# A change to a kernel

A Trainium2 kernel in Tile for eight cores. Each change is traced through the code before it is run; then its result is given, and at the end why.

## The inputs

From the reference program:

~~~python
kernel_name = 'mk_xattn_ffn_d2_seqx_r4_952b55'
~~~

The reference program's inputs, by name, type and shape, before any split over the cores:

~~~text
x: bfloat16 [8, 256, 256]
ctx_1024: bfloat16 [8, 256, 256]
L0_ffn_w_gate: bfloat16 [768, 256]
L0_ffn_w_up: bfloat16 [768, 256]
L0_ffn_w_down: bfloat16 [256, 768]
L1_xattn_Wq: bfloat16 [256, 256]
L1_xattn_bq: bfloat16 [256]
L1_xattn_Wk: bfloat16 [256, 256]
L1_xattn_bk: bfloat16 [256]
L1_xattn_Wv: bfloat16 [256, 256]
L1_xattn_bv: bfloat16 [256]
L1_xattn_Wo: bfloat16 [256, 256]
L1_xattn_bo: bfloat16 [256]
L1_ffn_W1: bfloat16 [8, 256, 512]
L1_ffn_b1: bfloat16 [8, 512]
L1_ffn_W2: bfloat16 [8, 512, 256]
L1_ffn_b2: bfloat16 [8, 256]
L1_ffn_Wr: bfloat16 [256, 8]
L1_ffn_br: bfloat16 [8]
~~~

## The kernel

This version passes the check below. Parts that the changes do not touch are left out, as marked.

~~~python
from concourse import mybir
import numpy as np
import ml_dtypes
BF = mybir.dt.bfloat16
F = mybir.dt.float32
I16 = mybir.dt.int16
I32 = mybir.dt.int32
U16 = mybir.dt.uint16
ALU = mybir.AluOpType
AX = mybir.AxisListType
ACT = mybir.ActivationFunctionType
CORES = ("core_a", "core_b", "hbm")
QMAX = 32767.0
NEG = -1.0e30
BOUND2 = 57600.0
def input_shard_spec():
    return {
        "x": (CORES, None, None),
        "ctx_1024": (CORES, None, None),
        "L0_ffn_w_gate": (CORES, None),
        "L0_ffn_w_up": (CORES, None),
        "L0_ffn_w_down": (CORES, None),
    }
def _mask():
    m = np.full((32, 32), NEG, np.float32)
    for s in range(2):
        for q in range(16):
            for k in range(q + 1):
                m[s * 16 + q, s * 16 + k] = 0.0
    return np.tile(m, (4, 8)).astype(ml_dtypes.bfloat16)
def _consts(nc):
    ident = nc.inline_tensor(np.eye(128, dtype=np.float32).astype(ml_dtypes.bfloat16), name="c_ident")
    identf = nc.inline_tensor(np.eye(128, dtype=np.float32), name="c_identf")
    mask = nc.inline_tensor(_mask(), name="c_mask")
    sel = np.zeros((2, 2, 128), np.float32)
    sel[0, 0] = 1
    sel[1, 1] = 1
    sel = nc.inline_tensor(sel, name="c_sel")
    blk = nc.inline_tensor(np.repeat(np.eye(4, dtype=np.float32), 32, axis=0).astype(ml_dtypes.bfloat16), name="c_blk")
    desc = nc.inline_tensor(np.tile(np.arange(8, 0, -1, dtype=np.float32), (128, 2)), name="c_desc")
    return ident, identf, mask, sel, desc, blk
def kernel(tc, ins, outs):
    nc = tc.nc
    out = outs[0]
    mm = nc.tensor.matmul
    V = nc.vector
    A = nc.scalar
    P = nc.gpsimd
    x, ctx = ins["x"], ins["ctx_1024"]
    c_ident, c_identf, c_mask, c_sel, c_desc, c_blk = _consts(nc)
    E = mybir.EngineType
# ... lines 52 to 57 left out
    ):
        def sb(shape, dt, name):
            return sp.tile(shape, dt, name=name)
        def ps2(dt=F):
            return pp2.tile([128, 2, 512 if dt is F else 1024], dt, name="w2b", tag="w2b")
        def ps1(dt=F):
            return pp1.tile([128, 512 if dt is F else 1024], dt, name="w1b", tag="w1b")
        xt = sb([128, 2, 256], BF, "xt")
        ct = sb([128, 2, 272], BF, "ct")
        ident = sb([128, 128], BF, "ident")
# ... lines 68 to 70 left out
        identf = sb([128, 128], F, "identf")
        sel = sb([2, 2, 128], F, "sel")
        desc = sb([128, 2, 8], F, "desc")
        blk = sb([128, 4], BF, "blk")
# ... lines 75 to 80 left out
        b1 = sb([32, 128], BF, "b1")
        b2 = sb([8, 256], BF, "b2")
        w1 = sb([128, 8, 2, 512], BF, "w1")
        w2 = sb([128, 8, 4, 256], BF, "w2")
        ones = sb([128, 512], BF, "ones")
        mhalf = sb([128, 2, 1], F, "mhalf")
        xn0 = sb([128, 2, 272], BF, "xn0")
# ... lines 88 to 98 left out
        V.memset(gst[:], 0.0)
        def load(eng, dst, src):
            eng.dma_start(out=dst, in_=src)
        S = nc.sync
# ... lines 103 to 105 left out
        load(A, wraw[:, 0], ins["L0_ffn_w_up"][:, :])
        load(S, wraw[:, 1], ins["L0_ffn_w_gate"][:, :])
        load(S, wraw[0:96, 2], ins["L0_ffn_w_down"].rearrange("o (q c) -> q o c", q=3))
        load(S, mask[:], c_mask[:])
        for i in range(4):
            base = (i % 2) * 128 + (i // 2) * 64
            load(S, vA[:, :, i, 0:16], ctx[0, base : base + 64, :].rearrange("(g s) (h d) -> (s h) g d", s=8, d=16))
        for n, nm in enumerate(("Wq", "Wk", "Wv", "Wo")):
            load(S, wx[:, n], ins["L1_xattn_" + nm].rearrange("(t p) c -> p t c", p=128))
        load(S, identf[:], c_identf[:])
        load(S, sel[:], c_sel[:])
        load(S, blk[:], c_blk[:])
        for n, nm in enumerate(("bq", "bk")):
            load(S, bst[:, n], ins["L1_xattn_" + nm].rearrange("(o c) -> o c", o=1))
        for n, nm in enumerate(("bv", "bo")):
            load(S, bvo[:, n], ins["L1_xattn_" + nm].rearrange("(o c) -> o c", o=1))
        load(S, desc[:].rearrange("p a b -> p (a b)"), c_desc[:])
        load(S, wr[:], ins["L1_ffn_Wr"].rearrange("(k p) e -> p k e", p=128))
        load(S, br[:], ins["L1_ffn_br"].rearrange("(o c) -> o c", o=1))
        load(S, b1[:], ins["L1_ffn_b1"].rearrange("e (k f) -> (e k) f", f=128))
        load(S, b2[:], ins["L1_ffn_b2"][:, :])
        for h in range(2):
            load(S, w1[:, 4 * h : 4 * h + 4].rearrange("p e k f -> p (e k) f"), ins["L1_ffn_W1"][4 * h : 4 * h + 4].rearrange("e (k p) f -> p (e k) f", p=128))
            load(S, w2[:, 4 * h : 4 * h + 4].rearrange("p e k f -> p (e k) f"), ins["L1_ffn_W2"][4 * h : 4 * h + 4].rearrange("e (k p) f -> p (e k) f", p=128))
        gu_all = sb([128, 4, 8, 96], BF, "gu_all")
        dn_all = sb([128, 6, 8, 32], BF, "dn_all")
        evs = [sb([2, 8, 1], F, f"ev{r}") for r in range(4)]
# ... lines 133 to 137 left out
        ) as cc:
            def bcast(dst, src, sem, pat):
                cc.remote_dma_broadcast_einops(dst, src, remote_sem=cc.sems[sem], repeat=pat)
                cc.wait_inc(cc.sems[sem], 16, acquire=[dst])
            def warm(n):
                w = ps1()
                for _ in range(n):
                    mm(w[:, 0:256], lhsT=ident[:], rhs=ones[:, 0:256], start=True, stop=True)
            def stats(src, tag):
                st = sb([128, 2, 6], F, "st" + tag)
                mv = sb([128, 2, 2], F, "mv" + tag)
                rs = sb([128, 2, 1], F, "rs" + tag)
                for t in range(2):
                    V.bn_stats(st[:, t], src[:, t])
                for t in range(2):
                    V.bn_aggr(mv[:, t], st[:, t])
                V.tensor_scalar(rs[:], mv[:, :, 1:2], 1e-5, None, ALU.add)
                P.tensor_tensor(rs[:], rs[:], mhalf[:], ALU.pow)
                return mv, rs
            def head_transpose(src, dst, engs):
                w = ps2()
                wv = w[:].rearrange("p b (h s) -> p (b h) s", s=64)
                for h in range(16):
                    for i in range(4):
                        mm(
                            wv[32 * i : 32 * i + 32, h],
                            lhsT=src[:, i % 2, 16 * h : 16 * h + 32],
                            rhs=ident[:, 64 * (i // 2) : 64 * (i // 2) + 64],
                            start=True, stop=True, tile_position=(0, 32 * i),
                        )
                for b, eng in enumerate(engs):
                    o = dst[:, :, 8 * b : 8 * b + 8].rearrange("p s h -> p h s")
                    if eng is V:
                        V.tensor_copy(o, wv[:, 8 * b : 8 * b + 8])
                    else:
                        A.copy(o, wv[:, 8 * b : 8 * b + 8])
            def transpose_tok(src, w):
                for k in range(2):
                    for t in range(2):
                        nc.tensor.transpose(w[:, 256 * k + 128 * t : 256 * k + 128 * t + 128], src[:, t, 128 * k : 128 * k + 128], ident[:])
            kT = sb([128, 64, 16], BF, "kT")
            qT = sb([128, 64, 16], BF, "qT")
            cT = sb([128, 2, 256], BF, "cT")
            head_transpose(ct, kT, (A, A))
            w = ps1(BF)
            transpose_tok(ct, w)
            A.copy(cT[:].rearrange("p k s -> p (k s)"), w[:, 0:512])
            mv0, rs0 = stats(xt[:], "0")
            wv3 = wraw[:].rearrange("p m (b k) -> p (m b) k", k=32)
            am = sb([96, 24], F, "am")
            V.tensor_reduce(am[:], wv3, AX.X, ALU.max, apply_absolute_value=True)
            for t in range(2):
                V.tensor_scalar(xn0[:, t, 0:256], xt[:, t], mv0[:, t, 0:1], rs0[:, t], ALU.subtract, ALU.mult)
            ws = sb([96, 24], F, "ws")
            V.tensor_scalar(ws[:], am[:], 1.0 / 7.0, 1e-12, ALU.mult, ALU.max)
            wri = sb([96, 24], F, "wri")
            V.reciprocal(wri[:], ws[:])
            wq = sb([96, 24, 32], F, "wq")
            P.tensor_tensor(wq[:], wv3, wri[:].unsqueeze(2).to_broadcast([96, 24, 32]), ALU.mult)
            P.memset(wqT[:], 0.0)
            head_transpose(xn0, qT, (V, A))
            PT = sb([128, 4, 8, 32], BF, "PT")
            nmx = sb([128, 4, 8], BF, "nmx")
            pe = sb([128, 4, 8, 32], BF, "pe")
            sps = [ps1() for _ in range(4)]
            wi = sb([96, 24, 32], I16, "wi")
            wc = sb([96, 24, 32], F, "wc")
            wd = sb([96, 24, 32], BF, "wd")
            def scores(i):
                s = sps[i]
                for j in range(4):
                    mm(
                        s[32 * j : 32 * j + 32, 0:256],
                        lhsT=ident[32 * i : 32 * i + 32, 32 * i : 32 * i + 32],
                        rhs=mask[32 * i : 32 * i + 32, :],
                        start=True, stop=False, tile_position=(32 * i, 32 * j), skip_group_check=True,
                    )
                for g in range(8):
                    for j in range(4):
                        cols = slice(g * 8 + 2 * j, g * 8 + 2 * j + 2)
                        mm(
                            s[32 * j : 32 * j + 32, 32 * g : 32 * g + 32],
                            lhsT=qT[32 * i : 32 * i + 16, cols, :].rearrange("p s h -> p (s h)"),
                            rhs=kT[32 * i : 32 * i + 16, cols, :].rearrange("p s h -> p (s h)"),
                            start=False, stop=False, tile_position=(32 * i, 32 * j), skip_group_check=True,
                        )
                V.tensor_reduce(nmx[:, i], s[:, 0:256].rearrange("p (g k) -> p g k", k=32), AX.X, ALU.max, negate=True)
            def soft(i):
                s = sps[i]
                mm(
                    s[:, 0:256].rearrange("p (g k) -> p g k", k=32), lhsT=ident[:],
                    rhs=nmx[:, i].unsqueeze(2).to_broadcast([128, 8, 32]), start=False, stop=True, skip_group_check=True,
                )
                A.activation(pe[:, i].rearrange("p g k -> p (g k)"), s[:, 0:256], ACT.Exp, scale=0.25)
            def ptrans(i):
                V.transpose(PT[:, i].rearrange("p g k -> p (g k)"), pe[:, i].rearrange("p g k -> p (g k)"))
            def av(i):
                for g in range(8):
                    for j in range(4):
                        mm(
                            ops[j // 2][32 * i : 32 * i + 32, j % 2, 32 * g : 32 * g + 32],
                            lhsT=vA[32 * j : 32 * j + 32, g, i, :],
                            rhs=PT[32 * j : 32 * j + 32, i, g, :],
                            start=True, stop=True, tile_position=(32 * j, 32 * i),
                        )
# ... lines 243 to 263 left out
            wT = sb([128, 3, 2, 96], BF, "wT")
            wTp = ps1(BF)
            for m in range(3):
                for k in range(2):
                    nc.tensor.transpose(wTp[:, (2 * m + k) * 96 : (2 * m + k) * 96 + 96], wdv[:, m, k], ident[0:96, 0:96])
            oT = sb([128, 16, 8, 4, 2], BF, "oT")
            for j in range(4):
                src = ops[j // 2][:, j % 2, 0:256].rearrange("p (g s q) -> p g s q", g=8, s=2)
                dst = oT[:, :, :, j, :].rearrange("p q g s -> p g s q")
                if j % 2:
                    A.copy(dst, src)
                else:
                    V.tensor_copy(dst, src)
            A.copy(wT[:].rearrange("p m k i -> p (m k i)"), wTp[:, 0:576])
            bcast(gu_all[:], wT[:, 0:2].rearrange("p m k i -> p (m k) i"), 0, "R p k i -> S p k R i")
            bcast(dn_all[:], wT[:, 2].rearrange("p k (q o) -> p (k q) o", q=3), 1, "R p k i -> S p k R i")
# ... lines 280 to 283 left out
            for b in range(2):
                at = ps1()
                atv = at[:, 0:272].rearrange("p (q t d) -> p q t d", q=8, t=2)
                for q in range(8 * b, 8 * b + 8):
                    for ih in range(2):
                        mm(
                            atv[64 * ih : 64 * ih + 64, q % 8],
                            lhsT=oT[:, q].rearrange("p g j s -> p (g j s)"),
                            rhs=ident[:, 64 * ih : 64 * ih + 64].rearrange("p (t d) -> p t d", t=2)[:, :, 0:17],
                            start=True, stop=True, tile_position=(0, 64 * ih),
                        )
                V.reciprocal(rden[:, b], atv[:, :, :, 16])
                V.tensor_tensor(x1v[:, b], atv[:, :, :, 0:16], rden[:, b].unsqueeze(3).to_broadcast([128, 8, 2, 16]), ALU.mult)
            for t in range(2):
                V.tensor_tensor(x1[:, t], x1[:, t], xt[:, t], ALU.add)
            wvoT = sb([128, 2, 2, 256], BF, "wvoT")
            b1T = sb([128, 32], F, "b1T")
            KT = sb([128, 4, 256], BF, "KT")
            bcol = sb([128, 2, 4], F, "bcol")
            bvT = sb([128, 2], BF, "bvT")
            bob = sb([128, 256], F, "bob")
            k2m = sb([4, 1], F, "k2m")
            def prep_w(n):
                w = ps1(BF)
                transpose_tok(wx[:, n], w)
                if n < 2:
                    A.copy(wqT[:, n, :, :, 0:16], w[:, 0:512].rearrange("p (k h d) -> p k h d", k=2, d=16))
                else:
                    A.copy(wvoT[:, n - 2], w[:, 0:512].rearrange("p (k c) -> p k c", k=2))
            def prep_bias():
                w = ps1()
                for n in range(2):
                    for hg in range(4):
                        mm(w[:, 4 * n + hg : 4 * n + hg + 1], lhsT=bqk[:, n, 4 * hg : 4 * hg + 4].rearrange("p h d -> p (h d)"), rhs=ones[0:1, 0:1], start=True, stop=True)
                for k in range(2):
                    mm(w[:, 8 + k : 9 + k], lhsT=bvo[0:1, 0, 128 * k : 128 * k + 128], rhs=ones[0:1, 0:1], start=True, stop=True)
                A.copy(bcol[:].rearrange("p n g -> p (n g)"), w[:, 0:8])
                A.copy(bvT[:], w[:, 8:10])
            def proj(dst_ps, n, src, hg):
                o = dst_ps[:, 256 * (hg % 2) : 256 * (hg % 2) + 256]
                for k in range(2):
                    mm(o, lhsT=wqT[:, n, k, 4 * hg : 4 * hg + 4].rearrange("p h d -> p (h d)"), rhs=src[:, k], start=(k == 0), stop=(k == 1))
                return o
            def prep_kv():
                for hp in range(2):
                    w = ps1()
                    o = [proj(w, 1, cT, hg) for hg in (2 * hp, 2 * hp + 1)]
                    for b in range(2):
                        hg = 2 * hp + b
                        A.activation(KT[:, hg], o[b], ACT.Identity, bias=bcol[:, 1, hg : hg + 1])
                w = ps1()
                for t in range(2):
                    for k in range(2):
                        mm(w[:, 256 * t : 256 * t + 256], lhsT=cT[:, k, 128 * t : 128 * t + 128], rhs=wvoT[:, 0, k], start=(k == 0), stop=(k == 1))
                A.copy(V1[:, :, :, 0:16], w[:].rearrange("p (t h d) -> p t h d", t=2, d=16))
            def prep_o():
                prep_w(3)
                w = ps1(BF)
                nc.tensor.transpose(w[:, 0:32], b1[:], ident[0:32, 0:32])
                A.copy(b1T[:], w[:, 0:32])
                w = ps1()
                mm(w[:, 0:256], lhsT=ones[0:1, 0:128], rhs=bvo[:, 1], start=True, stop=False)
                for k in range(2):
                    mm(w[:, 0:256], lhsT=bvT[:, k : k + 1].to_broadcast([128, 128]), rhs=wvoT[:, 1, k], start=False, stop=(k == 1))
                A.copy(bob[:], w[:, 0:256])
            def norm2(src, dst, tag):
                sq = sb([128, 4, 256], BF, "sq" + tag)
                V.tensor_tensor(sq[:], src[:], src[:], ALU.mult)
                w = ps2()
                for b in range(2):
                    mm(w[0:4, b], lhsT=blk[:], rhs=sq[:, 2 * b : 2 * b + 2].rearrange("p g s -> p (g s)"), start=True, stop=True)
                V.tensor_reduce(dst[:], w[0:4].rearrange("p b f -> p (b f)"), AX.X, ALU.max)
            prep_bias()
            prep_w(1)
            prep_w(2)
            prep_w(0)
            prep_kv()
            def send_max(loc, n, r):
                tp = ps2()
                nc.tensor.transpose(tp[0:n, 0, 0:128], loc[:], identf[:])
                V.tensor_reduce(gst[0:n, r : r + 1], tp[0:n, 0, 0:128], AX.X, ALU.max)
                bcast(evs[r][:], gst[:, r : r + 1], 2 + r, "R p f -> S p R f")
            def recv_max(n, r, floor):
                gp = ps2()
                for f in range(n):
                    mm(gp[:, 0, 8 * f : 8 * f + 8], lhsT=sel[:, f], rhs=evs[r][:].rearrange("p r f -> p (r f)"), start=True, stop=True)
                u = sb([128, n], F, f"gu{r}")
                inv = sb([128, n], F, f"gi{r}")
                junk = sb([128, 8 * n], F, f"gj{r}")
                for f in reversed(range(n)):
                    V.tensor_scalar(junk[:, 8 * f : 8 * f + 8], gp[:, 0, 8 * f : 8 * f + 8], 1.0 / QMAX, floor, ALU.mult, ALU.max, accum_out=u[:, f : f + 1])
                V.reciprocal(inv[:], u[:])
                return u, inv
            def floor_over(s, tag):
                f = sb([128, 1], F, "fl" + tag)
                V.reciprocal(f[:], s)
                V.tensor_scalar(f[:], f[:], 1e-12, None, ALU.mult)
                return f[:]
# ... lines 382 to 388 left out
            lj = sb([128, 2], F, "lj0")
            V.tensor_tensor_reduce(lj[:], am1[:], rs1[:].rearrange("p t o -> p (t o)"), 1.0, 0.0, ALU.mult, ALU.max, accum_out=lm[:])
            send_max(lm, 1, 0)
            xn1 = sb([128, 2, 256], F, "xn1")
            for t in range(2):
                V.tensor_scalar(xn1[:, t], yc[:, t], rs1[:, t], None, ALU.mult)
            xp = ps1()
            for t in range(2):
                for k in range(2):
                    nc.tensor.transpose(xp[:, 256 * k + 128 * t : 256 * k + 128 * t + 128], xn1[:, t, 128 * k : 128 * k + 128], identf[:])
            norm2(KT, k2m, "k")
            prep_o()
            s1, i1 = recv_max(1, 0, 1e-12)
            xi = sb([128, 2, 256], I16, "xi")
            xq = sb([128, 2, 256], BF, "xq")
            V.tensor_scalar(xi[:, 0], xp[:, 0:256], i1[:], None, ALU.mult)
            A.activation(xi[:, 1], xp[:, 256:512], ACT.Copy, scale=i1[:])
            for k in range(2):
                V.tensor_copy(xq[:, k], xi[:, k])
            fl2 = floor_over(s1[:], "2")
            guv = gu_all[:].rearrange("p (m k) r i -> p m k (r i)", m=2)
            p01 = [[ps1(), ps1()] for _ in range(2)]
            p2 = ps2()
            def piece(m, p):
                return p01[p][m][:] if p < 2 else p2[:, m]
            lp = sb([128, 2, 3], F, "lp")
            for p in range(3):
                for m in range(2):
# ... lines 417 to 419 left out
                    if p < 2:
                        V.tensor_reduce(lp[:, m, p : p + 1], piece(m, p), AX.X, ALU.max, apply_absolute_value=True)
            for m in range(2):
                V.tensor_reduce(lp[:, m, 2:3], piece(m, 2), AX.X, ALU.max, apply_absolute_value=True)
            lg = sb([128, 2], F, "lg")
            V.tensor_reduce(lg[:], lp[:], AX.X, ALU.max)
            send_max(lg, 2, 1)
            u2, i2 = recv_max(2, 1, fl2)
            nu = sb([128, 3, 512], I16, "nu")
            ng = sb([128, 3, 512], I16, "ng")
            th = sb([128, 3, 512], F, "th")
# ... lines 431 to 456 left out
            for p in range(3):
                if p == 1:
                    A.activation(nf[:, p], ff[:, p], ACT.Copy, scale=i3[:])
                else:
                    V.tensor_scalar(nf[:, p], ff[:, p], i3[:], None, ALU.mult)
                V.tensor_tensor(ff[:, p], nf[:, p], nu[:, p], ALU.mult)
                V.tensor_reduce(l4[:, p : p + 1], ff[:, p], AX.X, ALU.max, apply_absolute_value=True)
            l4m = sb([128, 1], F, "l4m")
            V.tensor_reduce(l4m[:], l4[:], AX.X, ALU.max)
            warm(16)
            send_max(l4m, 1, 3)
            r4 = sb([128, 1], F, "r4")
            V.scalar_tensor_tensor(r4[:], u3[:], r3[:], s2[:, 0:1], ALU.mult, ALU.mult)
            fl4 = floor_over(r4[:], "4")
            warm(12)
            u4, i4 = recv_max(1, 3, fl4)
            no = sb([128, 3, 512], I16, "no")
            nob = sb([128, 6, 256], BF, "nob")
            V.tensor_scalar(no[:, 0], ff[:, 0], i4[:], None, ALU.mult)
            A.activation(no[:, 1], ff[:, 1], ACT.Copy, scale=i4[:])
            V.tensor_copy(nob[:, 0:2], no[:, 0].rearrange("p (c s) -> p c s", c=2))
            V.tensor_scalar(no[:, 2], ff[:, 2], i4[:], None, ALU.mult)
            V.tensor_copy(nob[:, 2:4], no[:, 1].rearrange("p (c s) -> p c s", c=2))
            V.tensor_copy(nob[:, 4:6], no[:, 2].rearrange("p (c s) -> p c s", c=2))
# ... lines 481 to 491 left out
            xn2 = sb([128, 2, 256], BF, "xn2")
            mv2, rs2 = stats(x2[:], "2")
            x2b = sb([128, 2, 256], F, "x2b")
            for t in range(2):
                V.tensor_tensor(x2b[:, t], x2[:, t], bob[:], ALU.add)
            for t in range(2):
                V.tensor_scalar(xn2[:, t], x2[:, t], mv2[:, t, 0:1], rs2[:, t], ALU.subtract, ALU.mult)
            xT2 = sb([128, 2, 256], BF, "xT2")
            w = ps1(BF)
            transpose_tok(xn2, w)
            A.copy(xT2[:, 0], w[:, 0:256])
            V.tensor_copy(xT2[:, 1], w[:, 256:512])
            Qa = sb([128, 4, 256], BF, "Qa")
            for hp in range(2):
                w = ps1()
                o = [proj(w, 0, xT2, hg) for hg in (2 * hp, 2 * hp + 1)]
                V.tensor_scalar(Qa[:, 2 * hp], o[0], bcol[:, 0, 2 * hp : 2 * hp + 1], None, ALU.add)
                A.activation(Qa[:, 2 * hp + 1], o[1], ACT.Identity, bias=bcol[:, 0, 2 * hp + 1 : 2 * hp + 2])
            On = sb([128, 2, 256], BF, "On")
            rcd = sb([128, 2, 16], F, "rcd")
            q2m = sb([4, 1], F, "q2m")
            flag = sb([1, 1], I32, "flag")
            nd = [ps1(), ps1()]
            ndv = [n_[:, 0:272].rearrange("p (t h d) -> p t h d", t=2, d=17) for n_ in nd]
            tiles = {}
            def st(n):
                hg, hp = n // 2, n % 2
                s = ps2()
                for kt in range(2):
                    for h4 in (2 * hp, 2 * hp + 1):
                        mm(
                            s[:, h4 % 2, 256 * kt : 256 * kt + 256],
                            lhsT=KT[32 * h4 : 32 * h4 + 32, hg, 128 * kt : 128 * kt + 128],
                            rhs=Qa[32 * h4 : 32 * h4 + 32, hg, :],
                            start=True, stop=True, tile_position=(32 * h4, 0),
                        )
                px = rp.tile([128, 2, 2, 256], BF, name="pexp")
                A.activation(px[:].rearrange("p b k q -> p b (k q)"), s[:], ACT.Exp, scale=0.25)
                tiles[n] = px
            def pv(n):
                px = tiles.pop(n)
                for b in range(2):
                    for qt in range(2):
                        for kt in range(2):
                            mm(
                                ndv[n // 4][:, qt, (2 * n + b) % 8], lhsT=px[:, b, kt, 128 * qt : 128 * qt + 128],
                                rhs=V1[:, kt, 2 * n + b], start=(kt == 0), stop=(kt == 1),
                            )
            def normalize(half):
                hs = slice(8 * half, 8 * half + 8)
                for t in range(2):
                    V.reciprocal(rcd[:, t, hs], ndv[half][:, t, :, 16])
                    V.tensor_tensor(
                        On[:, t, 128 * half : 128 * half + 128].rearrange("p (h d) -> p h d", d=16), ndv[half][:, t, :, 0:16],
                        rcd[:, t, hs].unsqueeze(2).to_broadcast([128, 8, 16]), ALU.mult,
                    )
            def run(lo, hi):
                st(lo)
                for n in range(lo, hi):
                    if n + 1 < hi:
                        st(n + 1)
                    pv(n)
            def true_max():
                ngm = sb([128, 4, 2, 4, 32], BF, "ngm")
                P.memset(ngm[:], 0.0)
                for hg in range(4):
                    for hp in range(2):
                        s = ps2()
                        for h4 in (2 * hp, 2 * hp + 1):
                            for qt in range(2):
                                mm(
                                    s[:, h4 % 2, 256 * qt : 256 * qt + 256],
                                    lhsT=Qa[32 * h4 : 32 * h4 + 16, hg, 128 * qt : 128 * qt + 128],
                                    rhs=KT[32 * h4 : 32 * h4 + 16, hg, :],
                                    start=True, stop=True, tile_position=(32 * h4, 0),
                                )
                        V.tensor_reduce(
                            ngm[:, hg, :, 2 * hp : 2 * hp + 2, 16].rearrange("p q h -> p h q"),
                            s[:].rearrange("p b (q k) -> p b q k", q=2), AX.X, ALU.max, negate=True,
                        )
                    mp = ps1()
                    for qt in range(2):
                        mm(mp[:, 128 * qt : 128 * qt + 128], lhsT=ngm[:, hg, qt].rearrange("p h d -> p (h d)"), rhs=ident[:], start=True, stop=True)
                    V.tensor_tensor(Qa[:, hg], mp[:, 0:256], Qa[:, hg], ALU.add)
            norm2(Qa, q2m, "q")
            run(0, 2)
            fp = ps1()
            mm(fp[0:1, 0:1], lhsT=q2m[:], rhs=k2m[:], start=True, stop=True)
            V.tensor_scalar(flag[:], fp[0:1, 0:1], BOUND2, None, ALU.is_gt)
            run(2, 6)
            fv = nc.values_load(flag[0:1, 0:1], engines=[E.PE, E.DVE, E.Activation, E.Pool])
            with tc.If(fv != 0):
                true_max()
                run(0, 6)
            normalize(0)
            run(6, 8)
            normalize(1)
            OT = sb([128, 2, 256], BF, "OT")
            op = ps2()
            for k in range(2):
                w = ps1(BF)
                for t in range(2):
                    nc.tensor.transpose(w[:, 128 * t : 128 * t + 128], On[:, t, 128 * k : 128 * k + 128], ident[:])
                A.copy(OT[:, k], w[:, 0:256])
            for k in range(2):
                for t in range(2):
                    mm(op[:, t, 0:256], lhsT=OT[:, k, 128 * t : 128 * t + 128], rhs=wvoT[:, 1, k], start=(k == 0), stop=(k == 1))
            x3 = sb([128, 2, 256], F, "x3")
            for t in range(2):
                V.tensor_tensor(x3[:, t], op[:, t, 0:256], x2b[:, t], ALU.add)
            warm(14)
            xn3 = sb([128, 2, 256], BF, "xn3")
            mv3, rs3 = stats(x3[:], "3")
            for t in range(2):
                V.tensor_scalar(xn3[:, t], x3[:, t], mv3[:, t, 0:1], rs3[:, t], ALU.subtract, ALU.mult)
            xT3 = sb([128, 2, 256], BF, "xT3")
            w = ps1(BF)
            transpose_tok(xn3, w)
            A.copy(xT3[:, 0], w[:, 0:256])
            V.tensor_copy(xT3[:, 1], w[:, 256:512])
            hTs = [sb([128, 4, 256], BF, f"hT{e}") for e in range(8)]
            oh = sb([128, 2, 8], F, "oh")
            acc = sb([128, 2, 256], F, "acc")
            mine = sb([128, 2, 256], BF, "mine")
            ohb = sb([128, 2, 8], BF, "ohb")
            ohT = sb([8, 256], BF, "ohT")
            def router():
                rlp = ps1()
                rl = rlp[:, 0:16].rearrange("p (t e) -> p t e", t=2)
                for t in range(2):
                    mm(rl[:, t], lhsT=ones[0:1, 0:128], rhs=br[:], start=True, stop=False)
                    for k in range(2):
                        mm(rl[:, t], lhsT=xT3[:, k, 128 * t : 128 * t + 128], rhs=wr[:, k], start=False, stop=(k == 1))
                return rl
            def pick(rl):
                lmx = sb([128, 2, 1], F, "lmx")
                V.tensor_reduce(lmx[:], rl, AX.X, ALU.max)
                key = sb([128, 2, 8], F, "key")
                V.tensor_tensor(key[:], rl, lmx[:].to_broadcast([128, 2, 8]), ALU.is_equal)
                V.tensor_tensor(key[:], key[:], desc[:], ALU.mult)
                V.tensor_reduce(lmx[:], key[:], AX.X, ALU.max)
                V.tensor_tensor(oh[:], key[:], lmx[:].to_broadcast([128, 2, 8]), ALU.is_equal)
                V.tensor_copy(ohb[:], oh[:])
            def bias2():
                w = ps1(BF)
                for t in range(2):
                    nc.tensor.transpose(w[0:8, 128 * t : 128 * t + 128], ohb[:, t], ident[:])
                V.tensor_copy(ohT[:], w[0:8, 0:256])
            def bias2b():
                yb = ps1()
                for t in range(2):
                    mm(yb[:, 256 * t : 256 * t + 256], lhsT=ohT[:, 128 * t : 128 * t + 128], rhs=b2[:], start=True, stop=True)
                for t in range(2):
                    V.tensor_tensor(acc[:, t], yb[:, 256 * t : 256 * t + 256], x3[:, t], ALU.add)
            def up(e, nv):
                hpz = ps2()
                hvs = [hpz[:, f // 2, 256 * (f % 2) : 256 * (f % 2) + 256] for f in range(4)]
                for f in range(4):
                    for k in range(2):
                        mm(hvs[f], lhsT=w1[:, e, k, 128 * f : 128 * f + 128], rhs=xT3[:, k], start=(k == 0), stop=(k == 1))
                for f in range(4):
                    hv = hvs[f]
                    bias = b1T[:, 4 * e + f : 4 * e + f + 1]
                    if f < 4 - nv:
                        A.activation(hTs[e][:, f], hv, ACT.Relu, bias=bias)
                    else:
                        V.tensor_scalar(hTs[e][:, f], hv, bias, 0.0, ALU.add, ALU.max)
            def down(e, t):
                y = ps1()
                for f in range(4):
                    mm(y[:, 0:256], lhsT=hTs[e][:, f, 128 * t : 128 * t + 128], rhs=w2[:, e, f], start=(f == 0), stop=(f == 3))
                V.scalar_tensor_tensor((mine if e == 7 else acc)[:, t], y[:, 0:256], oh[:, t, e : e + 1], acc[:, t], ALU.mult, ALU.add)
            def emit(t):
                bcast(every[t][:], mine[:, t], 6 + t, "R p f -> S p R f")
                nc.sync.dma_start(out=out[:, 128 * t : 128 * t + 128, :].rearrange("r p c -> p r c"), in_=every[t][:])
            rl = router()
            up(0, 1)
            pick(rl)
            up(1, 1)
            bias2()
            up(2, 1)
            bias2b()
            for e in range(3, 8):
                down(e - 3, 0)
                up(e, 1)
            for e in range(5, 8):
                down(e, 0)
            emit(0)
            for e in range(8):
                down(e, 1)
            emit(1)
~~~

## The check

Each version is built for the chip and then run in the instruction-level simulator with its race detector on. The run must end, and the outputs must be finite and agree with the reference within bounds. A version can fail by a data race, a semaphore race, a deadlock, NaN or inf, wrong values, a read of memory that it has not written, or a refusal by the build. The simulator fills memory that was never written with NaN and refuses most reads of bytes that still belong to an earlier tile. Tile gives a tile its slot at its first write; tiles of one tag take their slots in the order in which the code first writes them, while other ready work may be reordered; a deadlock over slots is found when the kernel is built. The race detector takes semaphore waits and drains, with what follows from them, as order. Queue order serves between TensorE's matmuls and transposes, except in the row-tile case below; on another engine it does not order a compute instruction's write after an earlier compute instruction's read, whatever the distance. It also counts as data races, when nothing orders them, two engines on one PSUM bank and 32-partition quadrant, reads included; two matmuls from different row tiles of one tiling mode into one bank and quadrant; and two Pool instructions in which different Q7 cores both read or both write the same 16 partitions, the cores being counted from each operand's start partition. A wait on an engine's compute instruction covers its earlier compute instructions. Most reads of SBUF or PSUM bytes last written under another tensor's name are refused, padding included.

## Change 1, to the kernel above

~~~diff
--- before.py
+++ after.py
@@ -112,21 +112,27 @@
             load(S, vA[:, :, i, 0:16], ctx[0, base : base + 64, :].rearrange("(g s) (h d) -> (s h) g d", s=8, d=16))
         for n, nm in enumerate(("Wq", "Wk", "Wv", "Wo")):
             load(S, wx[:, n], ins["L1_xattn_" + nm].rearrange("(t p) c -> p t c", p=128))
+        def load1(e):
+            load(S, w1[:, e : e + 2].rearrange("p e k f -> p (e k) f"), ins["L1_ffn_W1"][e : e + 2].rearrange("e (k p) f -> p (e k) f", p=128))
+        def load2(eng, e):
+            load(eng, w2[:, e : e + 2].rearrange("p e k f -> p (e k) f"), ins["L1_ffn_W2"][e : e + 2].rearrange("e (k p) f -> p (e k) f", p=128))
+        load1(0)
         load(S, identf[:], c_identf[:])
         load(S, sel[:], c_sel[:])
         load(S, blk[:], c_blk[:])
+        load1(2)
         for n, nm in enumerate(("bq", "bk")):
             load(S, bst[:, n], ins["L1_xattn_" + nm].rearrange("(o c) -> o c", o=1))
         for n, nm in enumerate(("bv", "bo")):
             load(S, bvo[:, n], ins["L1_xattn_" + nm].rearrange("(o c) -> o c", o=1))
+        load1(4)
         load(S, desc[:].rearrange("p a b -> p (a b)"), c_desc[:])
         load(S, wr[:], ins["L1_ffn_Wr"].rearrange("(k p) e -> p k e", p=128))
         load(S, br[:], ins["L1_ffn_br"].rearrange("(o c) -> o c", o=1))
+        load1(6)
         load(S, b1[:], ins["L1_ffn_b1"].rearrange("e (k f) -> (e k) f", f=128))
         load(S, b2[:], ins["L1_ffn_b2"][:, :])
-        for h in range(2):
-            load(S, w1[:, 4 * h : 4 * h + 4].rearrange("p e k f -> p (e k) f"), ins["L1_ffn_W1"][4 * h : 4 * h + 4].rearrange("e (k p) f -> p (e k) f", p=128))
-            load(S, w2[:, 4 * h : 4 * h + 4].rearrange("p e k f -> p (e k) f"), ins["L1_ffn_W2"][4 * h : 4 * h + 4].rearrange("e (k p) f -> p (e k) f", p=128))
+        load2(S, 0)
         gu_all = sb([128, 4, 8, 96], BF, "gu_all")
         dn_all = sb([128, 6, 8, 32], BF, "dn_all")
         evs = [sb([2, 8, 1], F, f"ev{r}") for r in range(4)]
@@ -166,7 +172,7 @@
                             start=True, stop=True, tile_position=(0, 32 * i),
                         )
                 for b, eng in enumerate(engs):
-                    o = dst[:, :, 8 * b : 8 * b + 8].rearrange("p s h -> p h s")
+                    o = dst[:, 8 * b : 8 * b + 8]
                     if eng is V:
                         V.tensor_copy(o, wv[:, 8 * b : 8 * b + 8])
                     else:
@@ -175,19 +181,28 @@
                 for k in range(2):
                     for t in range(2):
                         nc.tensor.transpose(w[:, 256 * k + 128 * t : 256 * k + 128 * t + 128], src[:, t, 128 * k : 128 * k + 128], ident[:])
-            kT = sb([128, 64, 16], BF, "kT")
-            qT = sb([128, 64, 16], BF, "qT")
+            def transpose_two(src, dst):
+                for k in range(2):
+                    w = ps1(BF)
+                    for t in range(2):
+                        nc.tensor.transpose(w[:, 128 * t : 128 * t + 128], src[:, t, 128 * k : 128 * k + 128], ident[:])
+                    if k:
+                        V.tensor_copy(dst[:, k], w[:, 0:256])
+                    else:
+                        A.copy(dst[:, k], w[:, 0:256])
+            kT = sb([128, 16, 64], BF, "kT")
+            qT = sb([128, 16, 64], BF, "qT")
             cT = sb([128, 2, 256], BF, "cT")
             head_transpose(ct, kT, (A, A))
             w = ps1(BF)
             transpose_tok(ct, w)
             A.copy(cT[:].rearrange("p k s -> p (k s)"), w[:, 0:512])
             mv0, rs0 = stats(xt[:], "0")
+            for t in range(2):
+                V.tensor_scalar(xn0[:, t, 0:256], xt[:, t], mv0[:, t, 0:1], rs0[:, t], ALU.subtract, ALU.mult)
             wv3 = wraw[:].rearrange("p m (b k) -> p (m b) k", k=32)
             am = sb([96, 24], F, "am")
             V.tensor_reduce(am[:], wv3, AX.X, ALU.max, apply_absolute_value=True)
-            for t in range(2):
-                V.tensor_scalar(xn0[:, t, 0:256], xt[:, t], mv0[:, t, 0:1], rs0[:, t], ALU.subtract, ALU.mult)
             ws = sb([96, 24], F, "ws")
             V.tensor_scalar(ws[:], am[:], 1.0 / 7.0, 1e-12, ALU.mult, ALU.max)
             wri = sb([96, 24], F, "wri")
@@ -217,8 +232,8 @@
                         cols = slice(g * 8 + 2 * j, g * 8 + 2 * j + 2)
                         mm(
                             s[32 * j : 32 * j + 32, 32 * g : 32 * g + 32],
-                            lhsT=qT[32 * i : 32 * i + 16, cols, :].rearrange("p s h -> p (s h)"),
-                            rhs=kT[32 * i : 32 * i + 16, cols, :].rearrange("p s h -> p (s h)"),
+                            lhsT=qT[32 * i : 32 * i + 16, :, cols].rearrange("p h s -> p s h"),
+                            rhs=kT[32 * i : 32 * i + 16, :, cols].rearrange("p h s -> p s h"),
                             start=False, stop=False, tile_position=(32 * i, 32 * j), skip_group_check=True,
                         )
                 V.tensor_reduce(nmx[:, i], s[:, 0:256].rearrange("p (g k) -> p g k", k=32), AX.X, ALU.max, negate=True)
@@ -266,10 +281,10 @@
             for m in range(3):
                 for k in range(2):
                     nc.tensor.transpose(wTp[:, (2 * m + k) * 96 : (2 * m + k) * 96 + 96], wdv[:, m, k], ident[0:96, 0:96])
-            oT = sb([128, 16, 8, 4, 2], BF, "oT")
+            oT = sb([128, 4, 16, 8, 2], BF, "oT")
             for j in range(4):
                 src = ops[j // 2][:, j % 2, 0:256].rearrange("p (g s q) -> p g s q", g=8, s=2)
-                dst = oT[:, :, :, j, :].rearrange("p q g s -> p g s q")
+                dst = oT[:, j].rearrange("p q g s -> p g s q")
                 if j % 2:
                     A.copy(dst, src)
                 else:
@@ -288,7 +303,7 @@
                     for ih in range(2):
                         mm(
                             atv[64 * ih : 64 * ih + 64, q % 8],
-                            lhsT=oT[:, q].rearrange("p g j s -> p (g j s)"),
+                            lhsT=oT[:, :, q].rearrange("p j g s -> p g j s"),
                             rhs=ident[:, 64 * ih : 64 * ih + 64].rearrange("p (t d) -> p t d", t=2)[:, :, 0:17],
                             start=True, stop=True, tile_position=(0, 64 * ih),
                         )
@@ -337,22 +352,23 @@
                         mm(w[:, 256 * t : 256 * t + 256], lhsT=cT[:, k, 128 * t : 128 * t + 128], rhs=wvoT[:, 0, k], start=(k == 0), stop=(k == 1))
                 A.copy(V1[:, :, :, 0:16], w[:].rearrange("p (t h d) -> p t h d", t=2, d=16))
             def prep_o():
-                prep_w(3)
-                w = ps1(BF)
-                nc.tensor.transpose(w[:, 0:32], b1[:], ident[0:32, 0:32])
-                A.copy(b1T[:], w[:, 0:32])
-                w = ps1()
+                w = ps2(BF)
+                nc.tensor.transpose(w[:, 0, 0:32], b1[:], ident[0:32, 0:32])
+                A.copy(b1T[:], w[:, 0, 0:32])
+                w = ps2()[:, 0]
                 mm(w[:, 0:256], lhsT=ones[0:1, 0:128], rhs=bvo[:, 1], start=True, stop=False)
                 for k in range(2):
                     mm(w[:, 0:256], lhsT=bvT[:, k : k + 1].to_broadcast([128, 128]), rhs=wvoT[:, 1, k], start=False, stop=(k == 1))
                 A.copy(bob[:], w[:, 0:256])
-            def norm2(src, dst, tag):
+            def norm2(src, dst, tag, pool=None):
                 sq = sb([128, 4, 256], BF, "sq" + tag)
                 V.tensor_tensor(sq[:], src[:], src[:], ALU.mult)
-                w = ps2()
+                part = sb([4, 2], F, "sp" + tag)
                 for b in range(2):
-                    mm(w[0:4, b], lhsT=blk[:], rhs=sq[:, 2 * b : 2 * b + 2].rearrange("p g s -> p (g s)"), start=True, stop=True)
-                V.tensor_reduce(dst[:], w[0:4].rearrange("p b f -> p (b f)"), AX.X, ALU.max)
+                    w = ps1() if pool else ps2()[:, 0]
+                    mm(w[0:4, 0:512], lhsT=blk[:], rhs=sq[:, 2 * b : 2 * b + 2].rearrange("p g s -> p (g s)"), start=True, stop=True)
+                    V.tensor_reduce(part[:, b : b + 1], w[0:4, 0:512], AX.X, ALU.max)
+                V.tensor_reduce(dst[:], part[:], AX.X, ALU.max)
             prep_bias()
             prep_w(1)
             prep_w(2)
@@ -392,17 +408,19 @@
             xn1 = sb([128, 2, 256], F, "xn1")
             for t in range(2):
                 V.tensor_scalar(xn1[:, t], yc[:, t], rs1[:, t], None, ALU.mult)
-            xp = ps1()
+            xp = [ps1(), ps1()]
             for t in range(2):
                 for k in range(2):
-                    nc.tensor.transpose(xp[:, 256 * k + 128 * t : 256 * k + 128 * t + 128], xn1[:, t, 128 * k : 128 * k + 128], identf[:])
-            norm2(KT, k2m, "k")
-            prep_o()
+                    nc.tensor.transpose(xp[k][:, 128 * t : 128 * t + 128], xn1[:, t, 128 * k : 128 * k + 128], identf[:])
+            prep_w(3)
+            warm(3)
             s1, i1 = recv_max(1, 0, 1e-12)
             xi = sb([128, 2, 256], I16, "xi")
             xq = sb([128, 2, 256], BF, "xq")
-            V.tensor_scalar(xi[:, 0], xp[:, 0:256], i1[:], None, ALU.mult)
-            A.activation(xi[:, 1], xp[:, 256:512], ACT.Copy, scale=i1[:])
+            V.tensor_scalar(xi[:, 0], xp[0][:, 0:256], i1[:], None, ALU.mult)
+            A.activation(xi[:, 1], xp[1][:, 0:256], ACT.Copy, scale=i1[:])
+            for e in (2, 4, 6):
+                load2(A, e)
             for k in range(2):
                 V.tensor_copy(xq[:, k], xi[:, k])
             fl2 = floor_over(s1[:], "2")
@@ -424,6 +442,8 @@
             lg = sb([128, 2], F, "lg")
             V.tensor_reduce(lg[:], lp[:], AX.X, ALU.max)
             send_max(lg, 2, 1)
+            prep_o()
+            norm2(KT, k2m, "k")
             u2, i2 = recv_max(2, 1, fl2)
             nu = sb([128, 3, 512], I16, "nu")
             ng = sb([128, 3, 512], I16, "ng")
@@ -463,12 +483,12 @@
                 V.tensor_reduce(l4[:, p : p + 1], ff[:, p], AX.X, ALU.max, apply_absolute_value=True)
             l4m = sb([128, 1], F, "l4m")
             V.tensor_reduce(l4m[:], l4[:], AX.X, ALU.max)
-            warm(16)
+            warm(24)
             send_max(l4m, 1, 3)
             r4 = sb([128, 1], F, "r4")
             V.scalar_tensor_tensor(r4[:], u3[:], r3[:], s2[:, 0:1], ALU.mult, ALU.mult)
             fl4 = floor_over(r4[:], "4")
-            warm(12)
+            warm(3)
             u4, i4 = recv_max(1, 3, fl4)
             no = sb([128, 3, 512], I16, "no")
             nob = sb([128, 6, 256], BF, "nob")
@@ -497,16 +517,14 @@
             for t in range(2):
                 V.tensor_scalar(xn2[:, t], x2[:, t], mv2[:, t, 0:1], rs2[:, t], ALU.subtract, ALU.mult)
             xT2 = sb([128, 2, 256], BF, "xT2")
-            w = ps1(BF)
-            transpose_tok(xn2, w)
-            A.copy(xT2[:, 0], w[:, 0:256])
-            V.tensor_copy(xT2[:, 1], w[:, 256:512])
+            transpose_two(xn2, xT2)
             Qa = sb([128, 4, 256], BF, "Qa")
-            for hp in range(2):
-                w = ps1()
-                o = [proj(w, 0, xT2, hg) for hg in (2 * hp, 2 * hp + 1)]
-                V.tensor_scalar(Qa[:, 2 * hp], o[0], bcol[:, 0, 2 * hp : 2 * hp + 1], None, ALU.add)
-                A.activation(Qa[:, 2 * hp + 1], o[1], ACT.Identity, bias=bcol[:, 0, 2 * hp + 1 : 2 * hp + 2])
+            for hg in range(4):
+                o = proj(ps1(), 0, xT2, hg)
+                if hg % 2:
+                    A.activation(Qa[:, hg], o, ACT.Identity, bias=bcol[:, 0, hg : hg + 1])
+                else:
+                    V.tensor_scalar(Qa[:, hg], o, bcol[:, 0, hg : hg + 1], None, ALU.add)
             On = sb([128, 2, 256], BF, "On")
             rcd = sb([128, 2, 16], F, "rcd")
             q2m = sb([4, 1], F, "q2m")
@@ -551,8 +569,8 @@
                     if n + 1 < hi:
                         st(n + 1)
                     pv(n)
+            ngm = sb([128, 4, 2, 4, 32], BF, "ngm")
             def true_max():
-                ngm = sb([128, 4, 2, 4, 32], BF, "ngm")
                 P.memset(ngm[:], 0.0)
                 for hg in range(4):
                     for hp in range(2):
@@ -573,18 +591,35 @@
                     for qt in range(2):
                         mm(mp[:, 128 * qt : 128 * qt + 128], lhsT=ngm[:, hg, qt].rearrange("p h d -> p (h d)"), rhs=ident[:], start=True, stop=True)
                     V.tensor_tensor(Qa[:, hg], mp[:, 0:256], Qa[:, hg], ALU.add)
-            norm2(Qa, q2m, "q")
-            run(0, 2)
+            st(0)
+            st(1)
+            norm2(Qa, q2m, "q", ps1)
+            pv(0)
+            st(2)
             fp = ps1()
             mm(fp[0:1, 0:1], lhsT=q2m[:], rhs=k2m[:], start=True, stop=True)
             V.tensor_scalar(flag[:], fp[0:1, 0:1], BOUND2, None, ALU.is_gt)
-            run(2, 6)
+            pv(1)
+            st(3)
+            pv(2)
+            st(4)
+            pv(3)
+            normalize(0)
+            st(5)
+            pv(4)
             fv = nc.values_load(flag[0:1, 0:1], engines=[E.PE, E.DVE, E.Activation, E.Pool])
             with tc.If(fv != 0):
                 true_max()
-                run(0, 6)
-            normalize(0)
-            run(6, 8)
+                run(0, 4)
+                normalize(0)
+                st(4)
+                st(5)
+                pv(4)
+            st(6)
+            pv(5)
+            st(7)
+            pv(6)
+            pv(7)
             normalize(1)
             OT = sb([128, 2, 256], BF, "OT")
             op = ps2()
@@ -605,10 +640,7 @@
             for t in range(2):
                 V.tensor_scalar(xn3[:, t], x3[:, t], mv3[:, t, 0:1], rs3[:, t], ALU.subtract, ALU.mult)
             xT3 = sb([128, 2, 256], BF, "xT3")
-            w = ps1(BF)
-            transpose_tok(xn3, w)
-            A.copy(xT3[:, 0], w[:, 0:256])
-            V.tensor_copy(xT3[:, 1], w[:, 256:512])
+            transpose_two(xn3, xT3)
             hTs = [sb([128, 4, 256], BF, f"hT{e}") for e in range(8)]
             oh = sb([128, 2, 8], F, "oh")
             acc = sb([128, 2, 256], F, "acc")
@@ -641,8 +673,7 @@
                 yb = ps1()
                 for t in range(2):
                     mm(yb[:, 256 * t : 256 * t + 256], lhsT=ohT[:, 128 * t : 128 * t + 128], rhs=b2[:], start=True, stop=True)
-                for t in range(2):
-                    V.tensor_tensor(acc[:, t], yb[:, 256 * t : 256 * t + 256], x3[:, t], ALU.add)
+                V.tensor_tensor(x3[:].rearrange("p t c -> p (t c)"), yb[:], x3[:].rearrange("p t c -> p (t c)"), ALU.add)
             def up(e, nv):
                 hpz = ps2()
                 hvs = [hpz[:, f // 2, 256 * (f % 2) : 256 * (f % 2) + 256] for f in range(4)]
@@ -652,7 +683,7 @@
                 for f in range(4):
                     hv = hvs[f]
                     bias = b1T[:, 4 * e + f : 4 * e + f + 1]
-                    if f < 4 - nv:
+                    if f != 2 or not nv:
                         A.activation(hTs[e][:, f], hv, ACT.Relu, bias=bias)
                     else:
                         V.tensor_scalar(hTs[e][:, f], hv, bias, 0.0, ALU.add, ALU.max)
@@ -660,7 +691,7 @@
                 y = ps1()
                 for f in range(4):
                     mm(y[:, 0:256], lhsT=hTs[e][:, f, 128 * t : 128 * t + 128], rhs=w2[:, e, f], start=(f == 0), stop=(f == 3))
-                V.scalar_tensor_tensor((mine if e == 7 else acc)[:, t], y[:, 0:256], oh[:, t, e : e + 1], acc[:, t], ALU.mult, ALU.add)
+                V.scalar_tensor_tensor((mine if e == 7 else acc)[:, t], y[:, 0:256], oh[:, t, e : e + 1], (x3 if e == 0 else acc)[:, t], ALU.mult, ALU.add)
             def emit(t):
                 bcast(every[t][:], mine[:, t], 6 + t, "R p f -> S p R f")
                 nc.sync.dma_start(out=out[:, 128 * t : 128 * t + 128, :].rearrange("r p c -> p r c"), in_=every[t][:])
@@ -668,13 +699,14 @@
             up(0, 1)
             pick(rl)
             up(1, 1)
+            up(2, 1)
             bias2()
-            up(2, 1)
+            up(3, 1)
             bias2b()
-            for e in range(3, 8):
-                down(e - 3, 0)
+            for e in range(4, 8):
+                down(e - 4, 0)
                 up(e, 1)
-            for e in range(5, 8):
+            for e in range(4, 8):
                 down(e, 0)
             emit(0)
             for e in range(8):
~~~

### Trace

1. Hunks in diff order.
 - Loads: `w1` in four pairs on the sync queue, `w2` pair 0 there; pairs 2, 4, 6 later on the ScalarE queue.
 - `head_transpose` destination, `kT`, `qT` become [128,16,64]; new helper `transpose_two` (tag w1b).
 - `xn0` computed before `am`.
 - `scores` operands re-viewed; `oT` becomes [128,4,16,8,2], with its writer and reader.
 - `prep_o` uses w2b tiles and loses `prep_w(3)`; `norm2` takes one bank per half, through `part`.
 - `xp` becomes two w1b tiles; `prep_w(3)`, `warm(3)` follow it; `prep_o`, `norm2(KT)` move after `send_max(lg, 2, 1)`.
 - Warm counts change; `xT2`, `Qa`, `xT3` are evacuated by new routes.
 - `ngm` tile call moves out of `true_max`.
 - The attention pipeline around `tc.If` is unrolled by hand; `normalize(0)` runs before the If and inside it.
 - `bias2b` adds into `x3`; `down` reads `x3` for e == 0; `up` engine choice and final order change.

2. Loads. `load1` with 0, 2, 4, 6 writes experts 0-1, 2-3, 4-5, 6-7 of `w1`. `load2(S, 0)` writes experts 0-1 of `w2`, and `for e in (2, 4, 6): load2(A, e)` the other six. Every expert is written once, before `down`, and the two sides of each DMA have the same shape, [128, 4, 512] for `w1` and [128, 8, 256] for `w2`. Covered.

3. Layouts. `o = dst[:, 8 * b : 8 * b + 8]` is [128,8,64], the shape of `wv[:, 8b:8b+8]`. In `scores`, `qT[32*i:32*i+16, :, cols]` is [16,16,2], viewed as [16,2,16] with steps 1 and 64. Element order is s then h, as the old `(s h)` gave. Dim 0 remains the partition, which the Trainium skill's SBUF page demands. For `oT`, `oT[:, j]` is (q,g,s), rearranged to g,s,q like `src`. The reader `oT[:, :, q]` is (j,g,s), viewed as g,j,s: 64 columns in the old order. Values agree.

4. `xn0` order: its writer needs only `xt`, `mv0`, `rs0`, all produced just above. `am` reads `wraw` alone. No dependence is broken.

5. Does the middle section run out of w1b slots? The passing code holds `p01`, four w1b tiles at once, so four simultaneous tiles of that tag are taken as possible; the pool sizes themselves are left out. `xp[0]`, `xp[1]`, the `prep_w(3)` tile and the warm tile make four. The last two free themselves without `xp`. `xp` is freed by the two `xi` instructions, which need `i1` from `recv_max`, on tag w2b. `p01` then takes four. No cycle.

6. While `p01` and `p2` are held, `prep_o` and `norm2(KT)` run on w2b beside `p2`. `tp`, the two `prep_o` tiles, the two `norm2` tiles and `gp` each have a reader that waits on nothing later, and `gp` already lived beside `p2`. They can follow each other through one slot. `bvT`, `bvo`, `wvoT[:, 1]` and `KT` are written earlier: `prep_w(3)` comes before `recv_max(1, 0, 1e-12)`. `k2m` is first read after attention starts. Closed by those positions.

7. `norm2`: `ps2()[:, 0]` is [128,512], and `w[0:4, 0:512]` is one bank. The two maxima go to `part[:, 0:1]` and `part[:, 1:2]`, both written before `V.tensor_reduce(dst[:], part[:], ...)`. Same maximum as before.

8. `transpose_two` writes `dst[:, k]` from columns 0:256 for k = 0 and 1; both halves of `xT2` and `xT3` are filled. `proj` on a fresh tile uses columns 0:256 or 256:512 by `hg % 2`, inside the bank. `bcol[:, 0, hg]` matches each head group.

9. `bias2b` overwrites `x3` in place at equal addresses. `stats(x3[:], "3")` and `xn3` read it earlier in the code, and Tile tracks those dependencies. `down(0, t)` reads `x3` and writes `acc`; `down(1, t)` and on read `acc`; `down(7, t)` writes `mine`. `bias2b()` precedes the first `down`. The sum is unchanged.

10. `up` with nv = 1 sends f = 2 to VectorE and the other three to ScalarE. All four slices of `hTs[e]` are written. Final order: `up` 0..3, then `down(0..3, 0)` interleaved with `up` 4..7, then `down(4..7, 0)`. Each `down` follows its `up`.

11. Attention before the If, tracing `tiles`. `st(0)`, `st(1)` put tiles[0], tiles[1]; `pv(0)` pops 0; `st(2)`; `pv(1)`; `st(3)`; `pv(2)`; `st(4)`; `pv(3)`; `normalize(0)`; `st(5)`; `pv(4)`. At the If, `tiles` holds one entry, 5. Call it X: a `pexp` tile written by the Exp of that `st(5)`, with no reader yet. `nd[0]` has heads 0-7, and `nd[1]` has n = 4.

12. Inside the If, Python traces the body once whatever the flag will be. `run(0, 4)` adds and pops 0..3. `normalize(0)` rewrites half 0 of `On`. `st(4)` puts a new tile. The second `st(5)` executes `px = rp.tile([128, 2, 2, 256], BF, name="pexp")` and `tiles[n] = px`, so entry 5 becomes a second tile, Y. X is no longer referenced. `pv(4)` pops 4.

13. After the If: `st(6)`, then `pv(5)`. `px = tiles.pop(n)` returns Y on both runtime paths. Y's only writer is `A.activation(px[:]..., ACT.Exp, scale=0.25)` inside the If. Could that writer be skipped? It runs only when `fv != 0`, that is, when the sum of the four products of the maxima in `q2m` and `k2m` exceeds `BOUND2 = 57600.0`. In the old code `run(0, 6)` popped every entry inside the If and `run(6, 8)` began afresh, so no tile crossed the boundary; now one does.

14. Which path do these inputs take? The flag guards the exponent: 0.25·sqrt(57600) = 60. `xn2` is layer-normalised and heads have 16 dimensions. With ordinary weights, squared norms of some tens give products of a few thousand, and the four together stay under 57600. The generator is not printed, so this is likely rather than certain. With flag 0 the body is skipped, Y is never written, and `pv(5)` reads Y.

15. Could Y share X's slot and so hold the right numbers? Six `pexp` tiles are made between X and Y's turn, Y included, so a rotation of two or three slots could land there. The count of `rp` is left out. Even then the bytes were last written under X's name, and the check refuses such a read. In another slot they hold an earlier pair's exponentials, under a third name. Either way the read is refused before a value comparison.

16. Remaining: `ngm` is still first written by `P.memset` inside `true_max` and only read there. `fp` and the `norm2` tiles share w1b with `nd[0]`, and each is freed by its own reduction or compare. `nd[1]` is the same tile inside and outside the If, and its n = 4 columns exist on both paths.

17. Weighing: layouts, loads and slots close. The fault is `pv(5)` after the If reading the `pexp` tile created in the skipped branch. It is certain on every schedule when the flag is 0. The forecast is a refused read of unwritten or foreign bytes at `pv(5)`; a pass would need the flag set for these inputs.

Verdict before the run: it reads memory that it has not written, or goes out of bounds (chance of passing: 8 in 100).

### Result

The version was refused by the build.

~~~text
AssertionError: matmul: the stationary operand (lhsT) lowers to [[1024, 16], [1, 2], [64, 16]], which must be a [K, M] pattern with exactly one free dimension (got 3 dims including the partition dim); slice or rearrange lhsT so its free dims merge (the compiler back end: "RHS AP can only have one free dimension")
~~~

## Trying a fix

The message gives a stationary operand with steps and counts `[1, 2], [64, 16]` behind 16 partitions of row 1024. That is `qT` in `scores` after its change to [128, 16, 64]: s steps 1, h steps 64, and 2·1 is not 64, so they cannot merge. The `oT` read has the same slip: g, j, s step 2, 256, 1. Each needs one constant step in the required order, so `qT` and `oT` regain their old layouts. `kT` is the moving operand and stays head-major; the scores output is grouped to match it. `head_transpose` receives a head-first view of `qT`. Behind this lie trace steps 12 and 13: the second `st(5)` makes a tile written only inside the If. It has to rewrite the tile that `tiles` already holds.

~~~diff
--- before.py
+++ after.py
@@ -192,5 +192,5 @@
                         A.copy(dst[:, k], w[:, 0:256])
             kT = sb([128, 16, 64], BF, "kT")
-            qT = sb([128, 16, 64], BF, "qT")
+            qT = sb([128, 64, 16], BF, "qT")
             cT = sb([128, 2, 256], BF, "cT")
             head_transpose(ct, kT, (A, A))
@@ -211,5 +211,5 @@
             P.tensor_tensor(wq[:], wv3, wri[:].unsqueeze(2).to_broadcast([96, 24, 32]), ALU.mult)
             P.memset(wqT[:], 0.0)
-            head_transpose(xn0, qT, (V, A))
+            head_transpose(xn0, qT[:].rearrange("p s h -> p h s"), (V, A))
             PT = sb([128, 4, 8, 32], BF, "PT")
             nmx = sb([128, 4, 8], BF, "nmx")
@@ -232,6 +232,6 @@
                         cols = slice(g * 8 + 2 * j, g * 8 + 2 * j + 2)
                         mm(
-                            s[32 * j : 32 * j + 32, 32 * g : 32 * g + 32],
-                            lhsT=qT[32 * i : 32 * i + 16, :, cols].rearrange("p h s -> p s h"),
+                            s[32 * j : 32 * j + 32, 32 * g : 32 * g + 32].rearrange("p (s h) -> p s h", h=16),
+                            lhsT=qT[32 * i : 32 * i + 16, cols, :].rearrange("p s h -> p (s h)"),
                             rhs=kT[32 * i : 32 * i + 16, :, cols].rearrange("p h s -> p s h"),
                             start=False, stop=False, tile_position=(32 * i, 32 * j), skip_group_check=True,
@@ -282,8 +282,8 @@
                 for k in range(2):
                     nc.tensor.transpose(wTp[:, (2 * m + k) * 96 : (2 * m + k) * 96 + 96], wdv[:, m, k], ident[0:96, 0:96])
-            oT = sb([128, 4, 16, 8, 2], BF, "oT")
+            oT = sb([128, 16, 8, 4, 2], BF, "oT")
             for j in range(4):
                 src = ops[j // 2][:, j % 2, 0:256].rearrange("p (g s q) -> p g s q", g=8, s=2)
-                dst = oT[:, j].rearrange("p q g s -> p g s q")
+                dst = oT[:, :, :, j, :].rearrange("p q g s -> p g s q")
                 if j % 2:
                     A.copy(dst, src)
@@ -304,5 +304,5 @@
                         mm(
                             atv[64 * ih : 64 * ih + 64, q % 8],
-                            lhsT=oT[:, :, q].rearrange("p j g s -> p g j s"),
+                            lhsT=oT[:, q].rearrange("p g j s -> p (g j s)"),
                             rhs=ident[:, 64 * ih : 64 * ih + 64].rearrange("p (t d) -> p t d", t=2)[:, :, 0:17],
                             start=True, stop=True, tile_position=(0, 64 * ih),
@@ -544,5 +544,5 @@
                             start=True, stop=True, tile_position=(32 * h4, 0),
                         )
-                px = rp.tile([128, 2, 2, 256], BF, name="pexp")
+                px = tiles[n] if n in tiles else rp.tile([128, 2, 2, 256], BF, name="pexp")
                 A.activation(px[:].rearrange("p b k q -> p b (k q)"), s[:], ACT.Exp, scale=0.25)
                 tiles[n] = px
~~~

Both stationary views now merge to one free dimension, of 32 and 64 columns, in the old order, and tile sizes are unchanged. Entry 5 is one tile, written before the If on either path. It now holds a `pexp` slot through the If beside at most two others; with only two slots `pv(0)` can still free one. The remaining risk is a slot or PSUM fault in the reordered sections, which the build refusal had hidden. A pass is likely. Chance of passing: 77 in 100.

The patched version passed the check.

The pass confirms the old layouts of `qT` and `oT` with `kT` still head-major; nothing was run on a chip. For the check the patch cures the fault. It gives up the new `qT` and `oT` layouts. No run tested alone the grouped `scores` output or the reuse of `tiles[5]`, nor shows which way the flag went. The `rp` count is left out, so the printed code does not show how many `pexp` slots there are. The test "2·1 is not 64" in the try compares the wrong pair: two neighbouring dims merge when the outer step is the inner step times the inner count. In the refused `qT` view s is the outer dim, so its step would have to be 64·16 = 1024, and it is 1.

## Why change 1 failed

The deciding rule comes from the build's message: a stationary operand is a [K, M] pattern with exactly one free dimension. The rearranged `kT` view stays as `rhs` in the patched version, so the moving operand is not held to it. Before the change, h had step 1 and s step 16 in `qT`, which merged to 32 contiguous elements, and `(g j s)` in `oT` merged to 64.

On a chip. The build refuses this version, so no program exists and nothing reaches a chip.

The trace in hindsight. Step 3 stood at the cause and closed it on element order and dim 0, both of which hold. It did not ask whether a stationary operand may keep two free dims. The removed lines end in `"p s h -> p (s h)"` and `"p g j s -> p (g j s)"`; the new ones could not group those dims, and that was the sign.

The fault of steps 11 to 15 is real by the code, but no run showed it: the build stopped first, and flag 0 is only likely. In the patched version `tiles[n] if n in tiles` makes the `st(5)` before the If and the one inside it write the same tile, so `pv(5)` has a written tile on both paths. Step 17 repeats the omission of step 3 in "layouts, loads and slots close", and so missed that a build refusal precedes any run.

To carry over. When a layout change reorders the dims of a matmul's `lhsT`, write out its step and count pairs and check that the free dims still merge into one; a two-step view that is accepted as `rhs` is refused as `lhsT`.
